# A change to a kernel

A Trainium2 kernel in raw Bass. Each change is traced through the code before it is run; then its result is given, and at the end why.

## The inputs

From the reference program:

~~~python
kernel_name = 'mk_adaln_d1_jaxref_r4_70e246'
_drawn_inputs = setup_inputs
def setup_inputs(seed: int=0):
    np.random.seed(seed)
    _w = jnp.asarray
    def _L0_attn_setup():
        import jax, jax.numpy as jnp
        import numpy as np
        N_HEADS = 16
        D_MODEL = 256
        SEQ_LEN = 512
        BATCH = 4
        key = jax.random.key(seed)
        k1, k2, k3 = jax.random.split(key, 3)
        std = 1.0 / np.sqrt(D_MODEL)
        x = jax.random.normal(k1, (BATCH, SEQ_LEN, D_MODEL), dtype=jnp.float32)
        w_qkv = std * jax.random.normal(k2, (D_MODEL, 3 * D_MODEL), dtype=jnp.float32)
        w_o = std * jax.random.normal(k3, (D_MODEL, D_MODEL), dtype=jnp.float32)
        return {'x': x, 'w_qkv': w_qkv, 'w_o': w_o}
    _L0_attn_in = _L0_attn_setup()
    def _L0_ffn_setup():
        import jax, jax.numpy as jnp
        import numpy as np
        N_EXPERTS = 8
        TOP_K = 2
        D_MODEL = 256
        HIDDEN = 1024
        ROUTED_H = 256
        BATCH, SEQ = (2, 1024)
        key = jax.random.key(seed)
        ks = jax.random.split(key, 8)
        std = 0.02
        return {'x': jax.random.normal(ks[0], (BATCH, SEQ, D_MODEL), dtype=jnp.float32), 'w12': std * jax.random.normal(ks[1], (N_EXPERTS, 2 * ROUTED_H, D_MODEL), dtype=jnp.float32), 'w3': std * jax.random.normal(ks[2], (N_EXPERTS, D_MODEL, ROUTED_H), dtype=jnp.float32), 'shared_w1': std * jax.random.normal(ks[3], (HIDDEN, D_MODEL), dtype=jnp.float32), 'shared_w2': std * jax.random.normal(ks[4], (HIDDEN, D_MODEL), dtype=jnp.float32), 'shared_w3': std * jax.random.normal(ks[5], (D_MODEL, HIDDEN), dtype=jnp.float32), 'router_w': std * jax.random.normal(ks[6], (N_EXPERTS, D_MODEL), dtype=jnp.float32), 'expert_bias': jnp.zeros((N_EXPERTS,), dtype=jnp.float32)}
    _L0_ffn_in = _L0_ffn_setup()
    _L0_c = _w((lambda *s: np.random.randn(*s).astype(np.float32) * 0.05)(8, 256))
    _L0_wmod = _w((lambda *s: np.random.randn(*s).astype(np.float32) * 0.05)(256, 6 * 256) * 256 ** (-0.5))
    _d = {'L0_attn_x': _L0_attn_in['x'], 'L0_attn_w_qkv': _L0_attn_in['w_qkv'], 'L0_attn_w_o': _L0_attn_in['w_o'], 'L0_ffn_w12': _L0_ffn_in['w12'], 'L0_ffn_w3': _L0_ffn_in['w3'], 'L0_ffn_shared_w1': _L0_ffn_in['shared_w1'], 'L0_ffn_shared_w2': _L0_ffn_in['shared_w2'], 'L0_ffn_shared_w3': _L0_ffn_in['shared_w3'], 'L0_ffn_router_w': _L0_ffn_in['router_w'], 'L0_ffn_expert_bias': _L0_ffn_in['expert_bias'], 'L0_c': _L0_c, 'L0_wmod': _L0_wmod}
    _x0 = _d['L0_attn_x']
    _d['L0_attn_x'] = jax.random.normal(jax.random.fold_in(jax.random.key(seed), 1), (8, 1024, 256), dtype=_x0.dtype)
    del _x0
    return _d
def setup_inputs(seed=0):
    import zlib
    import numpy as np
    out = dict(_drawn_inputs(seed))
    spreads = {'L0_ffn_expert_bias': (0.0, 0.8)}
    factors = {'L0_ffn_w12': 8.0,
     'L0_ffn_w3': 8.0,
     'L0_ffn_shared_w1': 6.794,
     'L0_ffn_shared_w2': 6.728,
     'L0_ffn_shared_w3': 6.709,
     'L0_ffn_router_w': 8.0}
    for name, (base, spread) in spreads.items():
        noise = np.random.default_rng([zlib.crc32(name.encode()), seed]).standard_normal(out[name].shape)
        drawn = base * np.exp(spread * noise) if base else spread * noise
        out[name] = jnp.asarray(drawn.astype(out[name].dtype))
    for name, factor in factors.items():
        out[name] = (out[name] * factor).astype(out[name].dtype)
    return out
~~~

## The kernel

This version passes the check below. Parts that the changes do not touch are left out, as marked.

~~~python
from contextlib import ExitStack
import concourse.bass as bass
from concourse import mybir
ALU = mybir.AluOpType
ACT = mybir.ActivationFunctionType
AX = mybir.AxisListType
F32 = mybir.dt.float32
U32 = mybir.dt.uint32
I32 = mybir.dt.int32
BF16 = mybir.dt.bfloat16
F16 = mybir.dt.float16
P = 128
B, T, D = 8, 1024, 256
NH, HD = 16, 16
NT, NF = T // P, D // P
GH = 4
NG = NH // GH
VW = HD + 1
NE, RH, SH = 8, 256, 1024
NS = SH // RH
# ... lines 21 to 29 left out
ROW_HALF = 64
PAIRS = GH // 2
QC = 256
NQ = T // QC
# ... lines 34 to 36 left out
STEPS = NG * NQ
# ... lines 38 to 70 left out
TILES = (FULL_TILES, ALL_TILES - FULL_TILES)
SIX_DONE = (ROUND[0] * T * TOPK + NE * (ROWS - 1)) // ROWS
SCORE_AT, ID_AT = 2 * D, 2 * D + 2 * NE
RW = ID_AT + 2
ORDER = [(r, i) for r in range(2) for i in range(TILES[r])]
W_SCALE = 64.0
W_PART, A_PART = (0, 1, 0), (0, 0, 1)
UW = NF * 2 * RH + 2 * D
# ... lines 79 to 85 stand in the diff
    (55, "ln", 1), (66, "router", 1), (72, "route", 1), (73, "rank", 1), (74, "place", 1), (58, "up", 8), (64, "up", 9),
    (70, "up", 10), (73, "up", 11), (75, "up", 12), (77, "up", 13), (33, "load_x", 1),
)
SPILL = (
# ... lines 90 to 96 stand in the diff
    (52, "ln", 1), (55, "router", 1), (63, "route", 1), (64, "rank", 1), (65, "place", 1), (56, "up", 8), (59, "up", 9),
    (61, "up", 10), (63, "up", 11), (65, "up", 12), (69, "up", 13), (71, "up", 14), (74, "up", 15), (77, "down", 4), (79, "down", 5),
    (33, "load_x", 1),
# ... lines 100 to 110 left out
    at = {}
# ... lines 112 to 128 left out
LAST = (
    (1, "count", 0), (2, "lengths", 0),
    (24, "fetch", 0), (40, "table", 0), (42, "table_rest", 0, 0), (44, "table_rest", 0, 1), (59, "fetch", 1), (63, "fetch", 2), (72, "fetch", 3),
    (77, "first_tiles"), (14, "qk", 2), (34, "qk", 3), (75, "load_x", 0), (70, "load_gates"),
)
SPILL_OF_LAST = (
# ... lines 135 to 141 stand in the diff
    (50, "ln", 1), (56, "router", 1), (58, "route", 1), (68, "rank", 1), (70, "place", 1), (55, "up", 8), (59, "up", 9),
    (64, "up", 10), (68, "up", 11), (70, "up", 12), (77, "up", 13), (22, "load_x", 1), (29, "load_x1"), (32, "spread1", 0), (34, "spread1", 1),
    (37, "norm1"), (44, "turn", 0), (45, "turn", 1), (47, "qk", 0), (60, "qk", 1), (70, "v", 0), (75, "v", 1), (11, "qk", 2), (30, "qk", 3),
    (76, "load_x", 0), (58, "load_gates"),
)
TABLES = {"first": (FIRST,), "second": (SECOND,), "loop": (SPILL, TAIL, HEAD, ALWAYS), "last": (SPILL_OF_LAST, TAIL_OF_LAST, LAST), "end": ()}
# ... lines 148 to 154 stand in the diff
    [], [("var", 0)], [("norm2", 0, 0)], [("norm2", 0, 1)], [("halves", 0), ("op", 1), ("rest", 1)], [("var", 1)], [("ln", 0), ("norm2", 1, 0)],
    [("norm2", 1, 1)], [("router", 0), ("halves", 1)], [("route", 0)], [], [("ln", 1)], [("rank", 0), ("place", 0)], [("router", 1), ("scatter", 0)],
# ... lines 157 to 176 left out
    return sum(is_diag(i) for i in range(t + 1)) if t >= 0 else sum(is_diag(i) for i in range(t + 1 + SLOTS)) - DIAGS
# ... lines 178 to 183 stand in the diff
    units, tail, spill, head = BODY[v]
    out = []
    made = [[] for _ in range(SLOTS + 4)]
    for t in range(SLOTS if units else LAG + 2):
# ... lines 188 to 216 left out
        for e in extra:
# ... lines 218 to 223 stand in the diff
            elif e[0] not in readers:
                out.append(e)
# ... lines 226 to 230 left out
                out += [("max_turn", g)]
# ... lines 232 to 238 stand in the diff
            if i < len(END_TAIL):
# ... lines 240 to 262 left out
BODY = {"first": (True, False, False, True), "second": (True, True, False, True), "loop": (True, True, True, True),
        "last": (True, True, True, False), "end": (False, True, True, False)}
WORK = {v: work(v) for v in BODY}
# ... lines 266 to 274 stand in the diff
RINGED = tuple(READ)
LAST_USES = {("scores", SLOTS - BUFFERS + i): i for i in range(BUFFERS)}
# ... lines 277 to 279 left out
    now, free, owner, took, after = 0, [0] * BUFFERS, list(was), {}, {}
    closed = set(was)
    for kind, *at in WORK[v]:
        for of, reader in READER.items():
# ... lines 284 to 286 left out
        use = use_of((kind, *at))
        if kind in RINGED and use not in took:
# ... lines 289 to 296 left out
        if kind in RINGED and kind not in READER and (kind not in PARTS_OF or at[1] == PARTS_OF[kind] - 1):
# ... lines 298 to 311 left out
def adaln_layer(nc, x, w_qk, w_v, w_o, ffn_w, router_w, bias, c_t, w_mod, out):
# ... lines 313 to 325 left out
    with ExitStack() as ctx:
        def sb(name, shape, dt):
            return ctx.enter_context(nc.sbuf_tensor(name, shape, dt))
        def psum(name, shape, dt):
            return ctx.enter_context(nc.psum_tensor(name, shape, dt))
        def sem(name):
            return ctx.enter_context(nc.semaphore(name))
        arena = sb("arena", [P, 2 * NG * PAIRS * T + ARENA * 2 * GH * QC], F16)
        parts = sb("parts", [P, 2, 2, T], F16)
        rows16 = sb("rows16", [P, NT, RW], F16)
        x_sb = sb("x_sb", [P, NT, D], F32)
        norm = sb("norm", [P, NT, D], F32)
        feat = sb("feat", [P, NF, T], F32)
        feat1 = sb("feat1", [P, NF, T], F32)
        feat_parts = sb("feat_parts", [P, 2, NF, T], F16)
        hidden = sb("hidden", [P, 2, 2 * NS, 512], F16)
        v_sb = sb("v_sb", [P, NT, NH * VW + 16], F32)
        v_last = sb("v_last", [P, NT, GH * HD], F32)
        o_tok = sb("o_tok", [P, NT, D], F32)
        silu_h = sb("silu_h", [P, 2, 512], F32)
# ... lines 346 to 352 stand in the diff
        gates = sb("gates_sb", [P, 4, D], F32)
# ... lines 354 to 364 left out
        bias_sb = sb("bias_sb", [P, NE], F32)
# ... lines 366 to 397 left out
        rows32 = rows16[:, :, :].rearrange("p t n -> p (t n)").bitcast(F32).rearrange("p (t n) -> p t n", t=NT)
        pad_rows = rows32[:, 0:RT, :]
# ... lines 400 to 405 stand in the diff
        wmod_sb = flat[:, 0:NF * 2 * D].rearrange("p (f n) -> p f n", f=NF)
        wmod_rest = feat
# ... lines 408 to 411 left out
        guard = late_mod[:, 4 * D:8 * D].rearrange("p (a m n) -> p a m n", a=2, m=2)
# ... lines 413 to 416 left out
        w_up = [[ffn_sb[:, s, a, 0:NF * 2 * RH].rearrange("p (f n) -> p f n", f=NF) for a in range(2)] for s in range(NS)]
# ... lines 418 to 439 left out
        halves_a = [x[:, 4 * h:4 * h + 4, :] for x in (in_feat, o_tok) for h in range(2)]
# ... lines 441 to 447 stand in the diff
        misc = psum("misc", [P, 512], F32)
        attended = [pv, misc]
        bank_b = [x[:, :].bitcast(F16) for x in bank]
        weights_in, pool_set, gates_stored = sem("weights_in"), sem("pool_set"), sem("gates_stored")
# ... lines 452 to 464 left out
        head_turned, feat1_ready, feat1_low, wv_ready, feat1_whole = sem("head_turned"), sem("feat1_ready"), sem("feat1_low"), sem("wv_ready"), sem("feat1_whole")
# ... lines 466 to 469 left out
        diag_copied, diag_picked, diag_masked, diag_read = sem("diag_copied"), sem("diag_picked"), sem("diag_masked"), sem("diag_read")
# ... lines 471 to 483 stand in the diff
        pads_made, pads_out, table_ready, experts_in = sem("pads_made"), sem("pads_out"), sem("table_ready"), sem("experts_in")
# ... lines 485 to 496 left out
        def past(count):
            return not isinstance(count, int) or count > 0
        def at_unit(b, t):
            return b * SLOTS + (t + 1)
        def at_step(b, n):
            return b * STEPS + (n + 1)
# ... lines 503 to 512 left out
        def at_up(f, k):
            return f * UPS + (k + 1)
# ... lines 515 to 518 left out
        def at_half(f, h):
            return f * 2 + (h + 1)
# ... lines 521 to 526 left out
        ADDED = 16 * RT
# ... lines 528 to 533 stand in the diff
            return bank[USES[v][use]]
# ... lines 535 to 538 left out
        def _(sp):
            def load_x1(hb):
                sp.dma_start(rows[:, :, :], x_v[bass.ds(hb, 1)].rearrange("o p t d -> (o p) t d")).then_inc(x1_in, 16)
            def load_x(b, h):
# ... lines 543 to 560 left out
            def turn_rows(f, v, h):
                sp.wait_ge(row_low, at_half(f, h))
                if v == "second" and h == 0:
                    sp.wait_ge(zeroed, ZEROED)
                if past(f):
                    sp.wait_ge(up_full, at_up(f - 1, 8 * h + 7))
                    sp.wait_ge(router_full, at_half(f - 1, h))
# ... lines 568 to 573 stand in the diff
                g = ((e + 1) * 2 * UW - 1) // (2 * PAIRS * T)
# ... lines 575 to 630 left out
            def batch(b, v):
                f = b - 1
                units, tail, spill, head = BODY[v]
                for kind, *at in WORK[v]:
# ... lines 635 to 642 left out
                            load_share(n + 2)
# ... lines 644 to 649 stand in the diff
                    elif kind == "max_turn":
                        shift(b if at[0] else b + 1, at[0])
                    elif kind == "store":
# ... lines 653 to 656 left out
                        t = slice(4 * (h % 2), 4 * (h % 2) + 4)
# ... lines 658 to 663 stand in the diff
                        sp.wait_ge(zeros_made, 1)
# ... lines 665 to 710 left out
                    elif kind == "gates_out":
                        sp.wait_ge(guard_ready, 1)
                        sp.dma_start(gates_dram, guard[:, :, :, :]).then_inc(gates_stored, 16)
# ... lines 714 to 720 left out
            sp.dma_start(ct_sb, c_t).then_inc(c_in, 16)
# ... lines 722 to 728 stand in the diff
                load_share(n)
# ... lines 730 to 741 left out
        def _(pool):
            gp = nc.gpsimd
# ... lines 744 to 768 left out
            def select_max(b, g, p):
# ... lines 770 to 772 left out
                gp.affine_select(some, some, [[0, 2 * 4], [-1, P]], ALU.is_ge, NEG, 0, 1).then_inc(diag_masked, 1)
            def inverse_std(to, of, minus_half, added, count, done):
                gp.tensor_scalar(of, of, EPS, None, ALU.add).then_inc(added, 1)
                pool.wait_ge(added, count)
                gp.tensor_tensor(to, of, minus_half, ALU.pow).then_inc(done, 1)
            def head_low(hb, v, i):
                pool.wait_ge(feat1_whole, at_half(hb, i))
                pool.wait_ge(feat1_ready, at_half(hb, i))
                gp.tensor_tensor(feat1_parts[:, 1, i, :], whole1(v, i), feat1_parts[:, 0, i, :], ALU.subtract).then_inc(feat1_low, 1)
# ... lines 782 to 784 left out
            def norm2_inverse(f, h):
# ... lines 786 to 791 stand in the diff
                gp.tensor_tensor(rows16[:, t, D:2 * D], norm[:, t, :], rows16[:, t, 0:D], ALU.subtract).then_inc(row_low, 1)
            def row_rest(f, h):
                pool.wait_ge(chosen_ready, at_half(f, h))
                t = slice(4 * h, 4 * h + 4)
                gp.tensor_copy(row_scores[:, t, :], score[:, t, :]).then_inc(row_known, 1)
                gp.tensor_copy(row_ids[:, t, :], ids[:, bass.ds(f, 1), t].rearrange("p o t -> p t o")).then_inc(row_known, 1)
            def scatter(f, m):
# ... lines 799 to 803 left out
                for n in range(2 * m, 2 * m + 2):
                    gp.indirect_dma_start(list_dram, bass.IndirectOffsetOnAxis(ap=slot_now[:, n % TOPK, n // TOPK:n // TOPK + 1], axis=0),
                                          rows32[:, n // TOPK, :], None).then_inc(listed_done, 16)
# ... lines 807 to 832 left out
            def batch(b, v):
                f = b - 1
                units, tail, spill, head = BODY[v]
                for kind, *at in WORK[v]:
# ... lines 837 to 847 left out
                    elif kind == "turn":
# ... lines 849 to 854 stand in the diff
                        make_pads()
# ... lines 856 to 864 left out
                pool.sem_inc(hidden_low, 1)
# ... lines 866 to 871 stand in the diff
            batch(0, "first")
            batch(1, "second")
# ... lines 874 to 878 left out
        def _(act):
            sc = nc.scalar
            act.wait_ge(c_in, 16)
            sc.activation(silu_c.rearrange("p f b -> p (f b)"), ct_sb, ACT.Silu).then_inc(c_ready, 1)
            act.wait_ge(pool_set, POOL_SET)
            def modulate(to, src, f, done):
                sc.activation(to, src, ACT.Identity, bias=mod_col[:, f:f + 1], scale=mod_col[:, 2 + f:3 + f]).then_inc(done, 1)
# ... lines 886 to 923 left out
            def exps(b, v, t):
# ... lines 925 to 931 left out
                sc.activation(to[:, :, lo:QC], of[:, :, lo:QC], ACT.Exp, scale=SCALE / QK_SCALE ** 2).then_inc(exp_done, 1)
            def share(n):
# ... lines 934 to 939 left out
                to = ffn_sb[:, n, 0, :] if n < NS else expert_sb[n % 2][:, 0, :]
# ... lines 941 to 947 stand in the diff
                else:
                    sc.activation(silu_h[:, k % 2, :], of, ACT.Tanh, scale=0.5 / W_SCALE).then_inc(silu_ready, 1)
            def hide(f, v, k):
# ... lines 951 to 957 left out
                act.wait_ge(hidden_ready, at_up(f, k))
                sc.activation(hidden[:, 0, k % 8, :], silu_h[:, k % 2, :], ACT.Copy).then_inc(hidden_high, 1)
            def row_halves(f, v, h):
                if h == 0 or v in ("last", "end"):
                    act.wait_ge(head_turned, at_half(min(f + 1, B - 1), 1) if isinstance(f, int) else at_half(f + 1, 1))
# ... lines 963 to 971 left out
            def tile_silu_of(i, of):
# ... lines 973 to 975 left out
                sc.activation(tile_silu[i % 2].rearrange("p (h n) -> p h n", h=2), of[:, :].rearrange("p (h m n) -> p h m n", h=2, m=2)[:, :, 0, :],
                              ACT.Silu, scale=1.0 / W_SCALE).then_inc(silu_done, 1)
            def tile_hide(i):
# ... lines 979 to 981 left out
                sc.activation(tile_hidden[i % 3][:, 0, :, :].rearrange("p h n -> p (h n)"), tile_silu[i % 2], ACT.Copy).then_inc(tile_high, 1)
            def batch(b, v):
                f = b - 1
                units, tail, spill, head = BODY[v]
                for kind, *at in WORK[v]:
# ... lines 987 to 990 left out
                    elif kind == "raw":
# ... lines 992 to 1007 stand in the diff
                    elif kind == "halves":
# ... lines 1009 to 1039 left out
        def _(dve):
            vec = nc.vector
            count = [0]
            def chain(ins, base):
                count[0] += 1
                ins.then_inc(dve_step, 1)
                dve.wait_ge(dve_step, base + count[0])
# ... lines 1047 to 1060 left out
            def modulated(f, h, part, base):
# ... lines 1062 to 1064 left out
                for t in range(t0, t1):
                    vec.scalar_tensor_tensor(norm[:, t, :], x_sb[:, t, :], mean_var[:, t, 0:1], gates[:, 3, :],
                                             ALU.subtract, ALU.mult).then_inc(dve_step, 1)
# ... lines 1068 to 1075 left out
            def split(hb, v, g):
                dve.wait_ge(part_high, at_group(hb, g))
                vec.scalar_tensor_tensor(parts[:, g % 2, 1, :], buffer_of(v, ("qk", g))[:, :], QK_SCALE / W_SCALE, parts[:, g % 2, 0, :],
# ... lines 1079 to 1084 stand in the diff
                n = NH - GH
                vec.tensor_scalar(to[:, :, 0:n, :], of[:, :, 0:n, :], 1.0 / W_SCALE, None, ALU.mult)
                if v == "start":
                    vec.tensor_scalar(to[:, :, n:, :], of[:, :, n:, :], 1.0 / W_SCALE, None, ALU.mult).then_inc(v_ready, 1)
                else:
                    vec.tensor_scalar(v_last[:, t, :].rearrange("p t (h d) -> p t h d", d=HD), of[:, :, n:, :], 1.0 / W_SCALE, None, ALU.mult).then_inc(v_ready, 1)
# ... lines 1091 to 1095 left out
            def maxima(b, v, g, p):
                nk = MAX_CHUNKS[p % NCH][3]
                dve.wait_ge(max_full, at_max(b, g, p))
                kept(g, p, buffer_of(v, ("max", g, p))[:, :].rearrange("p (s q n) -> p s q n", s=2, n=nk)).then_inc(max_read, 1)
# ... lines 1100 to 1114 left out
            def normalise(b, n, base):
                g, c = n % STEPS // NQ, n % NQ
                dve.wait_ge(out_turned, at_step(b, n))
# ... lines 1118 to 1120 left out
                vec.tensor_tensor(to, o[:, :, 0:HD].rearrange("p (t j) d -> p t j d", j=GH),
                                  l_inv[:, n % 2, :].rearrange("p (t j) -> p t j", j=GH).unsqueeze(3).to_broadcast([P, 2, GH, HD]),
                                  ALU.mult).then_inc(o_ready, 1)
            def mix(f, v, k):
                dve.wait_ge(silu_ready, at_up(f, k))
                s = silu_h[:, k % 2, :]
                vec.scalar_tensor_tensor(s, s, 1.0, buffer_of(v, ("up", k))[:, 0:512], ALU.add, ALU.mult).then_inc(half_mixed, 1)
            def hide(f, v, k):
                if v == "end":
                    dve.wait_ge(silu_ready, at_up(f, k))
                else:
                    dve.wait_ge(half_mixed, at_up(f, k))
                dve.wait_ge(up_full, at_up(f, k))
                s, scale = silu_h[:, k % 2, :], 1.0 / W_SCALE if v == "end" else 0.5 / W_SCALE ** 2
                vec.scalar_tensor_tensor(s, buffer_of(v, ("up", k))[:, 512:1024], scale, s, ALU.mult, ALU.mult).then_inc(hidden_ready, 1)
            def take_down(f, v, k):
                if k % 4 == 0:
# ... lines 1138 to 1140 left out
                vec.tensor_tensor(norm[:, k % NT, :], buffer_of(v, ("down", k))[:, 0:D], x_sb[:, k % NT, :], ALU.add).then_inc(out_ready, 1)
            def rest(f, v, h, base):
# ... lines 1143 to 1146 left out
                dve.wait_ge(op_full, at_half(f, h))
                y = norm[:, 4 * h:4 * h + 4, :]
                vec.tensor_tensor(y, buffer_of(v, ("op", h))[:, :].rearrange("p (t d) -> p t d", d=D),
                                  gates[:, 0, :].unsqueeze(1).to_broadcast([P, 4, D]), ALU.mult).then_inc(op_read, 1)
                dve.wait_ge(op_read, at_half(f, h))
                ins = vec.tensor_tensor(x_sb[:, 4 * h:4 * h + 4, :], x_sb[:, 4 * h:4 * h + 4, :], y, ALU.add)
                ins.then_inc(rest_ready, 1)
            def spread2(f, h, base):
                dve.wait_ge(rest_ready, at_half(f, h))
                spread(base, x_sb, 4 * h, 4 * h + 4, var2_ready)
            def guards(v, base):
# ... lines 1158 to 1169 stand in the diff
                chain(vec.tensor_copy(guard[:, 1, 0, :], mod_rest[:, D:2 * D]), base)
                vec.tensor_scalar(guard[:, 1, 1, :], mod_rest[:, 2 * D:3 * D], 1.0, None, ALU.add).then_inc(guard_ready, 1)
# ... lines 1172 to 1209 left out
            def make_table(r, part, v, base):
                n, first, many = TILES[r], r * TILES[0], NE * (r + 1)
                tmp = table_tmp[r]
                tiles, end, step = (tmp[:, 16 * i:16 * i + many] for i in range(3))
                begin = tmp[:, 48:48 + many + 1]
                index, which, moved = (tmp[:, 72 + n * i:72 + n * (i + 1)] for i in range(3))
                past = table_past[r][:, 0:many * n].rearrange("p (i e) -> p i e", e=many)
# ... lines 1217 to 1295 left out
            def out_end():
                for m in range(OUT_EARLY, 2 * B - 2):
                    make_out(m)
                for h in range(2):
# ... lines 1300 to 1305 left out
                    vec.tensor_tensor(halves_b[c], halves_b[c], gate_row[B - 1].unsqueeze(1).to_broadcast([P, 4, D]), ALU.mult).then_inc(out_made, 1)
            def batch(b, v):
                f = b - 1
                units, tail, spill, head = BODY[v]
# ... lines 1310 to 1314 left out
                for kind, *at in WORK[v]:
# ... lines 1316 to 1318 left out
                        diag_max(b if at[0] else b + 1, *at)
# ... lines 1320 to 1327 stand in the diff
                    elif kind == "var":
# ... lines 1329 to 1353 left out
                    elif kind == "own":
# ... lines 1355 to 1363 stand in the diff
                    elif kind == "spread1":
# ... lines 1365 to 1443 left out
        def _(pe):
            mm = nc.tensor.matmul
# ... lines 1446 to 1455 left out
            def was_read(b, use):
# ... lines 1457 to 1473 left out
                elif kind == "max":
                    of = b if at[0] else b + 1
                    if OF_DIAG[at[1]]:
# ... lines 1477 to 1484 stand in the diff
                    pe.wait_ge(hidden_ready, at_up(b - 1, at[0]))
                elif kind == "down":
# ... lines 1487 to 1493 left out
            def take(b, v, use):
                was, here = AFTER[v][use]
                if was is not None:
                    was_read(b if here else b - 1, was)
                return buffer_of(v, use)
            def turn(to, src, f, ready, need, done):
                for t in range(NT):
                    pe.wait_ge(ready, need(t))
                    last = nc.tensor.transpose(to[:, t * P:(t + 1) * P], src[:, t, f * P:(f + 1) * P], ident[:, :])
                last.then_inc(done, 1)
# ... lines 1504 to 1546 left out
            def scores(b, v, t):
# ... lines 1548 to 1558 left out
            def values(b, u):
# ... lines 1560 to 1566 left out
                if kt == 0:
                    if past(at_step(b, n - 2)):
                        pe.wait_ge(o_ready, at_step(b, n - 2))
# ... lines 1570 to 1578 left out
            def turn_out(b, n):
                pe.wait_ge(raw_ready, at_step(b, n))
                for t in range(QC // P):
# ... lines 1582 to 1594 stand in the diff
                    pe.wait_ge(table_ready, ORDER[i][0] + 1)
# ... lines 1596 to 1619 left out
            def down(f, to, k, i):
# ... lines 1621 to 1626 left out
            def batch(b, v):
                f = b - 1
                units, tail, spill, head = BODY[v]
                for kind, *at in WORK[v]:
# ... lines 1631 to 1636 left out
                    elif kind == "max":
# ... lines 1638 to 1653 stand in the diff
                        to = take(b, v, ("router", h))
                        pe.wait_ge(feat_in[h], (f + 1) * TURNED)
# ... lines 1656 to 1681 left out
                    elif kind == "count":
                        to = take(b, v, ("count", at[0]))
                        pe.wait_ge(carried, 2 * sum(ROUND[:at[0] + 1]))
                        mm(to[:, 0:NE], ones[:, :], carry[:, :], start=True, stop=True).then_inc(count_full, 1)
                    elif kind == "up":
                        k, i = at
                        if i == 0:
                            to = take(b, v, ("up", k))
                            if k % 8 == 0:
                                pe.wait_ge(feat_in[k // 8], (f + 1) * TURNED)
                        up(buffer_of(v, ("up", k)), k % 8 // 2, k // 8 % 2, k % 2, i)
                    elif kind == "down":
                        k, i = at
                        if i == 0:
                            to = take(b, v, ("down", k))
                            pe.wait_ge(hidden_low, at_up(f, 8 * (k // 4) + 9))
# ... lines 1698 to 1735 left out
def kernel(**inputs):
# ... lines 1737 to 1743 left out
    w_v = tight(qkv[:, :, :, :, 2].transpose(1, 0, 2, 3, 4)).reshape(P, NF, D)
    w_o = tight(a["attn_w_o"].reshape(NF, P, D).transpose(1, 0, 2))
    def unit(w1, w2, w3):
        w_up = np.concatenate([w1, w2], 0).reshape(2 * RH, NF, P).transpose(2, 1, 0).reshape(P, -1)
# ... lines 1748 to 1766 left out
~~~

## The check

Each version is built for the chip and then run in the instruction-level simulator with its race detector on. The run must end, and the outputs must be finite and agree with the reference within bounds. A version can fail by a data race, a semaphore race, a deadlock, NaN or inf, wrong values, a read of memory that it has not written, or a refusal by the build. The simulator fills memory that was never written with NaN and refuses most reads of bytes that still belong to an earlier tile.

## Change 1, to the kernel above

~~~diff
--- before.py
+++ after.py
@@ -79,7 +79,7 @@
 UPS = 2 * NS * 2
 DOWNS = NT
 TAIL = (
-    (5, "ot", 0), (7, "ot", 1), (11, "op", 0), (12, "rest", 0), (13, "var", 0), (14, "norm2", 0, 0), (15, "norm2", 0, 1), (17, "halves", 0),
+    (5, "osp", 0), (5, "osp", 1), (6, "osp", 2), (7, "osp", 3), (11, "op", 0), (12, "rest", 0), (13, "var", 0), (14, "norm2", 0, 0), (15, "norm2", 0, 1), (17, "halves", 0),
     (18, "ln", 0), (20, "router", 0), (21, "route", 0), (23, "rank", 0), (24, "place", 0), (21, "up", 0), (24, "up", 1),
     (27, "up", 2), (30, "up", 3), (32, "up", 4), (35, "up", 5), (37, "up", 6), (44, "up", 7), (48, "down", 0), (52, "down", 1), (55, "down", 2),
     (56, "down", 3), (61, "store", 0), (37, "op", 1), (38, "rest", 1), (47, "var", 1), (51, "norm2", 1, 0), (53, "norm2", 1, 1), (54, "halves", 1),
@@ -90,7 +90,7 @@
     (4, "up", -2), (12, "up", -1), (15, "down", -4), (17, "down", -3), (18, "down", -2), (19, "down", -1), (27, "store", -1),
 )
 TAIL_OF_LAST = (
-    (5, "ot", 0), (6, "ot", 1), (11, "op", 0), (12, "rest", 0), (14, "var", 0), (16, "norm2", 0, 0), (17, "norm2", 0, 1), (18, "halves", 0),
+    (5, "osp", 0), (5, "osp", 1), (6, "osp", 2), (6, "osp", 3), (11, "op", 0), (12, "rest", 0), (14, "var", 0), (16, "norm2", 0, 0), (17, "norm2", 0, 1), (18, "halves", 0),
     (20, "ln", 0), (29, "router", 0), (34, "route", 0), (36, "rank", 0), (37, "place", 0), (24, "up", 0), (28, "up", 1),
     (30, "up", 2), (33, "up", 3), (35, "up", 4), (38, "up", 5), (41, "up", 6), (43, "up", 7), (46, "down", 0), (51, "down", 1), (53, "down", 2),
     (54, "down", 3), (66, "store", 0), (37, "op", 1), (38, "rest", 1), (39, "var", 1), (41, "norm2", 1, 0), (45, "norm2", 1, 1), (50, "halves", 1),
@@ -135,7 +135,7 @@
     (4, "up", -2), (12, "up", -1), (15, "down", -4), (17, "down", -3), (18, "down", -2), (19, "down", -1), (27, "store", -1),
 )
 SECOND = (
-    (6, "ot", 0), (6, "ot", 1), (8, "op", 0), (9, "rest", 0), (10, "var", 0), (11, "norm2", 0, 0), (13, "norm2", 0, 1), (14, "halves", 0),
+    (6, "osp", 0), (6, "osp", 1), (6, "osp", 2), (6, "osp", 3), (8, "op", 0), (9, "rest", 0), (10, "var", 0), (11, "norm2", 0, 0), (13, "norm2", 0, 1), (14, "halves", 0),
     (16, "ln", 0), (18, "router", 0), (19, "route", 0), (22, "rank", 0), (23, "place", 0), (21, "up", 0), (24, "up", 1),
     (26, "up", 2), (30, "up", 3), (32, "up", 4), (34, "up", 5), (36, "up", 6), (38, "up", 7), (42, "down", 0), (43, "down", 1), (46, "down", 2),
     (50, "down", 3), (56, "store", 0), (33, "op", 1), (34, "rest", 1), (41, "var", 1), (42, "norm2", 1, 0), (45, "norm2", 1, 1), (47, "halves", 1),
@@ -148,7 +148,7 @@
 TABLES = {v: tuple(by_slot(x) for x in tables) for v, tables in TABLES.items()}
 END_BEGIN = [
     [("fetch", 4), ("fetch", 5), ("fetch", 6), ("fetch", 7)],
-    [("down", -2)], [("ot", 0), ("ot", 1)], [("down", -1)], [("store", -1), ("load_x", 1)], [("op", 0), ("rest", 0)],
+    [("down", -2)], [("osp", 0), ("osp", 1), ("osp", 2), ("osp", 3)], [("down", -1)], [("store", -1), ("load_x", 1)], [("op", 0), ("rest", 0)],
     [("xr", 0), ("xr", 1), ("tup", 0), ("tlo", 0)], [("xr", 2), ("tup", 1), ("tlo", 1)],
 ]
 END_TAIL = [
@@ -178,6 +178,8 @@
 def end_of(n):
     return STEP_END[n] if n >= 0 else STEP_END[n + STEPS] - SLOTS
 PARTS_OF = {"up": 6, "down": 3}
+AFTER_PART = {(False, "up", 5): lambda k: [("silu", k), ("mix", k), ("hide", k)],
+              (True, "up", 5): lambda k: [("silu", k), ("hide", k)]}
 def tile_step(i):
     return [("xr", i + 3)] * (i + 3 < ALL_TILES) + [("tup", i + 2)] * (i + 2 < ALL_TILES) + [("ty", i)] + [("tlo", i + 2)] * (i + 2 < ALL_TILES)
 def work(v):
@@ -218,6 +220,7 @@
             if e[0] in PARTS_OF:
                 for x in range(PARTS_OF[e[0]]):
                     out.append((*e, x))
+                    out += AFTER_PART.get((v == "end", e[0], x), lambda k: [])(e[1])
                     if x == 1:
                         out += maxes[1:]
                         maxes = maxes[:1]
@@ -232,7 +235,9 @@
     if not units:
         def put(items):
             for e in items:
-                out.extend([(*e, x) for x in range(PARTS_OF[e[0]])] if e[0] in PARTS_OF else [e])
+                for x in range(PARTS_OF.get(e[0], 1)):
+                    out.append((*e, x) if e[0] in PARTS_OF else e)
+                    out.extend(AFTER_PART.get((v == "end", e[0], x), lambda k: [])(e[-1]))
         for items in END_BEGIN:
             put(items)
         for i in range(ALL_TILES):
@@ -266,9 +271,9 @@
 WORK["start"] = [("turn", 0), ("turn", 1), ("qk", 0), ("qk", 1), ("v", 0), ("v", 1)]
 WORK["start"] += [("max", 0, p) for p in range(MAXES)] + [("max_turn", 0)]
 BUFFERS = 3
-BUSY = {"scores": 4, "values": 8, "max": 5, "up": 6, "down": 13, "op": 46, "ot": 14, "router": 9, "turn": 14,
+BUSY = {"scores": 4, "values": 8, "max": 5, "up": 6, "down": 13, "op": 46, "router": 9, "turn": 14,
         "qk": 46, "v": 46, "turn_out": 5, "max_turn": 8, "rank": 4, "count": 1, "mods": 60, "tup": 28, "ty": 15}
-READ = {"scores": 15, "max": 18, "up": 13, "down": 7, "op": 17, "ot": 15, "router": 6, "turn": 17,
+READ = {"scores": 15, "max": 18, "up": 13, "down": 7, "op": 17, "router": 6, "turn": 17,
         "qk": 30, "v": 17, "max_turn": 14, "rank": 6, "count": 4, "mods": 16, "tup": 18, "ty": 9}
 READ_MASKED = 18
 READER = {"op": "rest", "rank": "place", "count": "lengths"}
@@ -346,7 +351,7 @@
         o_raw = sb("o_raw", [P, 2, QC], F32)
         wqk_sb = sb("wqk_sb", [P, 2, NG, NF, P], F16)
         wv_sb = sb("wv_sb", [P, 2, NF, D], F16)
-        wo_sb = sb("wo_sb", [P, NF, D], F32)
+        wo_sb = sb("wo_sb", [P, 2, NF, D], F16)
         rw_sb = sb("rw_sb", [P, 2, NF, NE], F16)
         ffn_sb = sb("ffn_sb", [P, NS, 2, UW], F16)
         shift_rows = sb("shift_rows", [SHIFT * GH, T], F16)
@@ -400,6 +405,8 @@
         wqk_in = flat[:, 3072:4096].rearrange("p (g f n) -> p g f n", g=NG, f=NF)
         wv_in = flat[:, 1024:1024 + NF * D].rearrange("p (f n) -> p f n", f=NF)
         feat1_parts = feat1[:, :, :].rearrange("p f n -> p (f n)").bitcast(F16).rearrange("p (a f n) -> p a f n", a=2, f=NF)
+        wo_in = v_last[:, :, :].rearrange("p t d -> p (t d)").rearrange("p (f n) -> p f n", f=NF)
+        o_feat = feat[:, :, :].rearrange("p f n -> p (f n)").bitcast(F16).rearrange("p (a f n) -> p a f n", a=2, f=NF)
         rw_in = flat[:, 7424:7424 + NF * NE].rearrange("p (f n) -> p f n", f=NF)
         ct_sb = score[:, 0:NF * B // NE, :].rearrange("p t e -> p (t e)")
         silu_c = choice[:, 0:NF * B // NE, :].rearrange("p t e -> p (t e)").rearrange("p (f b) -> p f b", f=NF)
@@ -441,7 +448,7 @@
         halves_b = [x[:, 4 * h:4 * h + 4, :] for x in (in_v, rows) for h in range(2)]
         gate_parts = ((wqk_sb[:, :, :, :, :].rearrange("p a g f n -> p (a g f n)").bitcast(F32), 0, 4),
                       (wv_sb[:, :, :, :].rearrange("p a f n -> p (a f n)").bitcast(F32), 4, 2),
-                      (wo_sb[:, :, :].rearrange("p f n -> p (f n)"), 6, 2))
+                      (wo_sb[:, :, :, :].rearrange("p a f n -> p (a f n)").bitcast(F32), 6, 2))
         gate_row = [to[:, n * D:(n + 1) * D] for to, _, many in gate_parts for n in range(many)]
         bank = [psum(f"bank{i}", [P, 1024], F32) for i in range(BUFFERS)]
         pv = psum("pv", [P, 512], F32)
@@ -471,13 +478,15 @@
         rows_ready, shift_in = sem("rows_ready"), sem("shift_in")
         att_full, exp_done, masked, values_done = sem("att_full"), sem("exp_done"), sem("masked"), sem("values_done")
         raw_ready, out_turned, o_ready = sem("raw_ready"), sem("out_turned"), sem("o_ready")
-        ot_full, ot_ready, op_full, op_read, rest_ready = sem("ot_full"), sem("ot_ready"), sem("op_full"), sem("op_read"), sem("rest_ready")
+        o_high, o_low, wo_ready = sem("o_high"), sem("o_low"), sem("wo_ready")
+        o_in = [sem(f"o_in{h}") for h in range(2)]
+        op_full, op_read, rest_ready = sem("op_full"), sem("op_read"), sem("rest_ready")
         row_high, row_low, row_known = sem("row_high"), sem("row_low"), sem("row_known")
         feat_in = [sem(f"feat_in{h}") for h in range(2)]
         router_full, score_ready, chosen_ready = sem("router_full"), sem("score_ready"), sem("chosen_ready")
         rank_full, slots_ready, carried, count_full, count_read = (sem(n) for n in ("rank_full", "slots_ready", "carried", "count_full", "count_read"))
         listed_done = sem("listed_done")
-        up_half, up_full, silu_ready, half_mixed, hidden_ready = (sem(n) for n in ("up_half", "up_full", "silu_ready", "half_mixed", "hidden_ready"))
+        up_full, silu_ready, half_mixed, hidden_ready = (sem(n) for n in ("up_full", "silu_ready", "half_mixed", "hidden_ready"))
         hidden_high, hidden_low = sem("hidden_high"), sem("hidden_low")
         down_full, out_ready = sem("down_full"), sem("out_ready")
         gb_stored, zeros_made, zeroed = sem("gb_stored"), sem("zeros_made"), sem("zeroed")
@@ -528,6 +537,7 @@
         STACK = 16 * 4 * len(Q_PART)
         SHIFTED = 16 * 2
         TURNED = 16 * 4
+        O_SPLIT = NQ
         PADS_OUT = 16 * (NE + 1)
         LISTED = 16 * TOPK * NT // 2
         def buffer_of(v, use):
@@ -568,6 +578,14 @@
                 for t in range(4 * h, 4 * h + 4):
                     sp.dma_start_transpose(feat_parts[:, :, :, t * P:(t + 1) * P].rearrange("p a f n -> p (a f) n"),
                                            rows16[:, t, 0:2 * D]).then_inc(feat_in[h], 16)
+            def turn_o(f, c):
+                sp.wait_ge(o_low, f * O_SPLIT + c + 1)
+                sp.wait_ge(feat1_low, at_half(min(f + 1, B - 1), 1))
+                if past(f):
+                    sp.wait_ge(op_full, at_half(f - 1, 1))
+                for t in range(2 * c, 2 * c + 2):
+                    sp.dma_start_transpose(o_feat[:, :, :, t * P:(t + 1) * P].rearrange("p a f n -> p (a f) n"),
+                                           rows16[:, t, 0:2 * D]).then_inc(o_in[c // 2], 16)
             def list_rows(row, n=ROWS):
                 return list_dram[bass.ds(row, n), :].rearrange("(t p) d -> p t d", p=P)
             def fetch(e):
@@ -644,6 +662,7 @@
                     elif kind == "load_x1":
                         if tail:
                             sp.wait_ge(listed_done, at_half(f, 0) * LISTED)
+                            sp.wait_ge(o_in[1], b * TURNED)
                         else:
                             sp.wait_ge(head_turned, at_half(b, 1))
                         load_x1(b + 1)
@@ -658,6 +677,8 @@
                         sp.dma_start(base_v[bass.ds(f + h // 2, 1)].rearrange("o p t d -> (o p) t d")[:, t, :], norm[:, t, :]).then_inc(part_done, 16)
                     elif kind == "ln":
                         turn_rows(f, v, at[0])
+                    elif kind == "osp":
+                        turn_o(f, at[0])
                     elif kind == "fetch":
                         fetch(at[0])
                     elif kind == "zero":
@@ -722,7 +743,7 @@
             load_x1(0)
             sp.dma_start(wmod_sb, w_mod[:, :, 0:2 * D]).then_inc(mod_in, 16)
             sp.dma_start(wqk_in, w_qk).then_inc(qk_in, 16)
-            for dst, src in ((wv_in, w_v), (wo_sb[:, :, :], w_o), (rw_in, router_w), (bias_sb[:, :], bias)):
+            for dst, src in ((wv_in, w_v), (wo_in, w_o), (rw_in, router_w), (bias_sb[:, :], bias)):
                 sp.dma_start(dst, src).then_inc(weights_in, 16)
             sp.dma_start(wmod_rest[:, :, :], w_mod[:, :, 2 * D:6 * D]).then_inc(mod_rest_in, 16)
             for n in range(2):
@@ -786,6 +807,17 @@
                 pool.wait_ge(var2_ready, at_half(f, h))
                 t = slice(4 * h, 4 * h + 4)
                 inverse_std(rstd[:, 0, t], mean_var[:, t, 1], root[:, t], eps2_added, at_half(f, h), inv2_ready)
+            def split_wo():
+                pool.wait_ge(weights_in, 16 * 4)
+                gp.tensor_scalar(wo_in, wo_in, W_SCALE, None, ALU.mult).then_inc(wo_ready, 1)
+                pool.wait_ge(wo_ready, 1)
+                gp.tensor_copy(wo_sb[:, 0, :, :], wo_in).then_inc(wo_ready, 1)
+                pool.wait_ge(wo_ready, 2)
+                gp.tensor_tensor(wo_sb[:, 1, :, :], wo_in, wo_sb[:, 0, :, :], ALU.subtract).then_inc(wo_ready, 1)
+            def o_rest(f, c):
+                pool.wait_ge(o_high, f * O_SPLIT + c + 1)
+                t = slice(2 * c, 2 * c + 2)
+                gp.tensor_tensor(rows16[:, t, D:2 * D], o_tok[:, t, :], rows16[:, t, 0:D], ALU.subtract).then_inc(o_low, 1)
             def row_halves(f, h):
                 pool.wait_ge(row_high, at_half(f, h))
                 t = slice(4 * h, 4 * h + 4)
@@ -849,6 +881,8 @@
                         head_low(b + 1, v, at[0])
                     elif kind == "halves":
                         row_halves(f, at[0])
+                    elif kind == "osp":
+                        o_rest(f, at[0])
                     elif kind == "route":
                         row_rest(f, at[0])
                     elif kind == "pads":
@@ -866,6 +900,7 @@
             norm1_inverse(0)
             pool.wait_ge(wv_ready, 1)
             gp.memset(zeros, 0.0).then_inc(zeros_made, 1)
+            split_wo()
             for p in range(MAXES):
                 if OF_DIAG[p]:
                     select_max(0, 0, p)
@@ -941,7 +976,7 @@
                 sc.activation(to, stage[n % 2], ACT.Copy, scale=W_SCALE).then_inc(w_high, 1)
             def silu(f, v, k):
                 act.wait_ge(hidden_low, at_up(f, k))
-                act.wait_ge(up_half, at_up(f, k))
+                act.wait_ge(up_full, at_up(f, k))
                 of = buffer_of(v, ("up", k))[:, 0:512]
                 if v == "end":
                     sc.activation(silu_h[:, k % 2, :], of, ACT.Silu, scale=1.0 / W_SCALE).then_inc(silu_ready, 1)
@@ -992,16 +1027,19 @@
                         raw_copy(b, at[0])
                     elif kind == "max_turn":
                         shift_copy(b if at[0] else b + 1, v, at[0])
-                    elif kind == "ot":
-                        act.wait_ge(ot_full, at_half(f, at[0]))
-                        act.wait_ge(feat1_low, at_half(min(b, B - 1), 1))
-                        sc.activation(feat[:, at[0], :], buffer_of(v, ("ot", at[0]))[:, :], ACT.Copy).then_inc(ot_ready, 1)
+                    elif kind == "osp":
+                        c = at[0]
+                        act.wait_ge(o_ready, at_step(f, STEPS - NQ + c))
+                        act.wait_ge(head_turned, at_half(min(b, B - 1), 1))
+                        if past(f):
+                            act.wait_ge(listed_done, at_half(f - 1, 1) * LISTED)
+                        sc.activation(rows16[:, 2 * c:2 * c + 2, 0:D], o_tok[:, 2 * c:2 * c + 2, :], ACT.Copy).then_inc(o_high, 1)
                     elif kind == "router":
                         h = at[0]
                         act.wait_ge(router_full, at_half(f, h))
                         sc.activation(score[:, 4 * h:4 * h + 4, :].rearrange("p t e -> p (t e)"), buffer_of(v, ("router", h))[:, 0:4 * NE],
                                       ACT.Exp, scale=-1.0 / W_SCALE).then_inc(score_ready, 1)
-                    elif kind == "up" and at[1] == len(W_PART) - 1:
+                    elif kind == "silu":
                         silu(f, v, at[0])
                     elif kind == "hid":
                         hide(f, v, at[0])
@@ -1079,6 +1117,8 @@
                                          ALU.mult, ALU.subtract).then_inc(part_low, 1)
             def take_v(hb, v, h):
                 dve.wait_ge(v_full, at_half(hb, h))
+                if v == "first":
+                    dve.wait_ge(wo_ready, 3)
                 t = slice(4 * h, 4 * h + 4)
                 to = v_sb[:, t, 0:NH * VW].rearrange("p t (h d) -> p t h d", d=VW)[:, :, :, 0:HD]
                 of = buffer_of(v, ("v", h))[:, :].rearrange("p (t h d) -> p t h d", t=4, d=HD)
@@ -1158,12 +1198,12 @@
                 dve.wait_ge(mods_full, 1)
                 vec.tensor_copy(mod_rest, buffer_of(v, ("mods",))[0:B, :]).then_inc(mods_read, 1)
                 dve.wait_ge(mods_read, 1)
-                for m, idx in ((0, 0), (1, 3)):
+                for m, idx, size in ((0, 0, 1.0 / W_SCALE), (1, 3, 1.0)):
                     g = mod_rest[:, idx * D:(idx + 1) * D]
-                    chain(vec.tensor_scalar(guard[:, 0, m, :], g, 0.0, 2.0, ALU.is_ge, ALU.mult), base)
+                    chain(vec.tensor_scalar(guard[:, 0, m, :], g, 0.0, 2.0 * size, ALU.is_ge, ALU.mult), base)
                     vec.scalar_tensor_tensor(guard[:, 1, m, :], g, -1.0, g, ALU.mult, ALU.max).then_inc(dve_step, 1)
                     count[0] += 1
-                    chain(vec.tensor_scalar(guard[:, 0, m, :], guard[:, 0, m, :], -1.0, None, ALU.add), base)
+                    chain(vec.tensor_scalar(guard[:, 0, m, :], guard[:, 0, m, :], -size, None, ALU.add), base)
                     chain(vec.scalar_tensor_tensor(guard[:, 0, m, :], guard[:, 1, m, :], 0.25, guard[:, 0, m, :], ALU.max, ALU.mult), base)
                 chain(vec.tensor_scalar(gb_sb, guard[:, 0, 1, :], 1.0 / W_SCALE, None, ALU.mult), base)
                 chain(vec.reciprocal(guard[:, 0, 1, :], gb_sb), base)
@@ -1320,8 +1360,8 @@
                     elif kind == "shifts":
                         shifts(b if at[0] else b + 1, at[0], base)
                     elif kind == "normalise":
-                        if at[0] == 0 and tail:
-                            dve.wait_ge(ot_full, at_half(f, 1))
+                        if 0 <= at[0] < O_SPLIT and tail:
+                            dve.wait_ge(o_low, f * O_SPLIT + at[0] + 1)
                         normalise(b, at[0], base)
                     elif kind == "rest":
                         rest(f, v, at[0], base)
@@ -1355,9 +1395,9 @@
                         own(at[0])
                     elif kind == "out_end":
                         out_end()
-                    elif kind == "up" and at[1] == len(W_PART) and v != "end":
+                    elif kind == "mix":
                         mix(f, v, at[0])
-                    elif kind == "up" and at[1] == PARTS_OF["up"] - 1:
+                    elif kind == "hide":
                         hide(f, v, at[0])
                     elif kind == "down" and at[1] == PARTS_OF["down"] - 1:
                         take_down(f, v, at[0])
@@ -1477,8 +1517,6 @@
                         pe.wait_ge(diag_copied, at_diag(of, *at))
                     else:
                         pe.wait_ge(max_read, at_plain(of, *at))
-                elif kind == "ot":
-                    pe.wait_ge(ot_ready, at_half(b - 1, at[0]))
                 elif kind == "op":
                     pe.wait_ge(op_read, at_half(b - 1, at[0]))
                 elif kind == "up":
@@ -1582,13 +1620,16 @@
                     last = nc.tensor.transpose(attended[n % 2][:, QC + t * P:QC + (t + 1) * P], o_raw[:, n % 2, t * P:(t + 1) * P], ident[:, :])
                 last.then_inc(out_turned, 1)
             def up(to, s, c, h, x):
-                m, i = x // len(W_PART), x % len(W_PART)
-                for f in range(NF):
-                    last = mm(to[:, 512 * m:512 * m + 512], w_up[s][W_PART[i]][:, f, m * RH + h * P:m * RH + (h + 1) * P],
-                              feat_parts[:, A_PART[i], f, c * 512:(c + 1) * 512],
-                              start=(i == 0 and f == 0), stop=(i == len(W_PART) - 1 and f == NF - 1))
-                if i == len(W_PART) - 1:
-                    last.then_inc(up_full if m else up_half, 1)
+                i, f = x // NF, x % NF
+                for turn in range(2):
+                    for m in ((0, 1), (0, 1))[turn]:
+                        half = m ^ turn
+                        r = slice(ROW_HALF * half, ROW_HALF * half + ROW_HALF)
+                        last = mm(to[:, 512 * m:512 * m + 512], w_up[s][W_PART[i]][r, f, m * RH + h * P:m * RH + (h + 1) * P],
+                                  feat_parts[r, A_PART[i], f, c * 512:(c + 1) * 512],
+                                  start=(x == 0 and turn == 0), stop=(x == PARTS_OF["up"] - 1 and turn == 1))
+                if x == PARTS_OF["up"] - 1:
+                    last.then_inc(up_full, 1)
             expert = {}
             def know_expert(i):
                 if ORDER[i][1] == 0:
@@ -1638,16 +1679,17 @@
                         max_rows(b, v, *at)
                     elif kind == "max_turn":
                         max_turn(b, v, at[0])
-                    elif kind == "ot":
-                        turn(take(b, v, ("ot", at[0])), o_tok, at[0], o_ready, lambda t: at_step(f, STEPS - 1), ot_full)
                     elif kind == "op":
                         h = at[0]
                         to = take(b, v, ("op", h))
-                        pe.wait_ge(ot_ready, at_half(f, 1))
+                        pe.wait_ge(o_in[h], (f + 1) * TURNED)
+                        if v == "second":
+                            pe.wait_ge(wo_ready, 3)
                         for t in range(4):
-                            for i in range(NF):
-                                last = mm(to[:, t * D:(t + 1) * D], feat[:, i, (4 * h + t) * P:(4 * h + t + 1) * P], wo_sb[:, i, :],
-                                          start=(i == 0), stop=(i == NF - 1))
+                            for x in range(len(W_PART)):
+                                for i in range(NF):
+                                    last = mm(to[:, t * D:(t + 1) * D], o_feat[:, A_PART[x], i, (4 * h + t) * P:(4 * h + t + 1) * P],
+                                              wo_sb[:, W_PART[x], i, :], start=(x == 0 and i == 0), stop=(x == len(W_PART) - 1 and i == NF - 1))
                         last.then_inc(op_full, 1)
                     elif kind == "router":
                         h = at[0]
~~~

### Trace

1. Hunks in order.
 - Tables TAIL, TAIL_OF_LAST, SECOND, END_BEGIN: two `ot` items become four `osp` items.
 - AFTER_PART and `put`: emit `silu`, `mix`, `hide` after part 5 of `up`.
 - BUSY/READ: lose `ot`.
 - `wo_sb`: becomes [P,2,NF,D] F16. New views are `wo_in` on `v_last` and `o_feat` on `feat`; the `gate_parts` view changes.
 - Semaphores: `ot_full`, `ot_ready`, `up_half` go; `o_high`, `o_low`, `wo_ready`, `o_in[2]` come.
 - SP: `turn_o`, an added wait in `load_x1`, and w_o now lands in `wo_in`.
 - Pool: `split_wo`, `o_rest`. ACT: `osp`, and `silu` waits `up_full`.
 - DVE: `wo_ready` wait in `take_v`, guard scale, `normalise` waits, `mix`/`hide` kinds.
 - PE: `up` in row halves, `op` from three products.

2. Sizes. `wo_sb` was 2*256*4 = 2048 B and is now 2*2*256*2 = 2048 B. `wo_in` needs 512 fp32, and `v_last` has 8*64 = 512. `o_feat` is 2*2*1024*2 = 8192 B, and `feat` is 2*1024*4 = 8192 B. The `gate_parts` bitcast gives 512 fp32, two rows of 256. Net semaphores rise by two. Nothing grows in SBUF.

3. Does `wo_in` hold w_o when split, and is it free before `v_last` is written? SP loads it under `weights_in`, and Pool waits for 64, the sum of four loads, so no partial count is used. Pool scales it, waits 1, copies the high part, waits 2, subtracts to the low part, count 3. The first `v_last` write is `take_v` in a version other than "start". In "first" it waits `wo_ready` 3. PE waits 3 in "second", its first `op`. All operands are SBUF, legal for GpSimd. Closed.

4. Scale. `op` now yields 64 times the old product. In `guards`, m=0 has size 1/64: (g>=0)*2/64 - 1/64 = ±1/64, then times max(|g|,0.25). `rest` multiplies by `gates[:, 0, :]`, so the factor cancels. For m=1 size is 1.0 as before. The pairs W_PART (0,1,0), A_PART (0,0,1) give hh, lh, hl, a 2^-22-order loss. Values hold.

5. `rows16` for o. ACT osp writes columns 0:D of two tiles per c; Pool writes D:2D after `o_high`. Earlier owners are the scatters of f-1 and x1 of batch b. ACT waits `listed_done` at 2(f-1)+2 halves times 128, and `head_turned` for b. Pool waits through `o_high`. Later owners: `row_halves(f,h)` follows norm2(h), rest(h), op_full(h), and `op` waits `o_in[h]` (f+1)*64. Each c adds 2*16 = 32 to `o_in[c//2]`, so 64 per half per batch: c=0,1 to [0], c=2,3 to [1]. The total 64 means all four transposes landed. At f=0 the wait is 64, at f=7 it is 512. `load_x1` waits `o_in[1]` b*64 = (f+1)*64; half 0 follows through `listed_done` of f half 0. Closed for those owners.

6. Is another owner of `rows16` missed at f=0? `pad_rows` is `rows32[:, 0:RT, :]`, written by `make_pads` and sent under `pads_out`. The osp branch names no `pads_out` wait. The placement of "pads", and the waits around it, are in omitted lines. This stays an unresolved risk, not a finding.

7. `o_feat` bytes. `turn_o` waits `o_low` f*4+c+1, `feat1_low` for b, and `op_full` of f-1. `feat1_low` at that count closes the whole-feature readers, as the former ACT write relied on. At f=0 the wmod readers on PE precede the values matmuls that lead to `o_ready`, if `mods` stands in "first"; its slot is not printed. `min(f + 1, B - 1)` on a loop value has the same form as the earlier `min(b, B - 1)`, but `row_halves` guards such a `min` by type. How the value compares is not shown; a small doubt remains. The transposes all go on SP, one stream, so the Trainium skill's DMA page on two transposing streams is not met.

8. `o_tok` reuse. `normalise(b,n)` for n=0..3 waits `o_low` f*4+n+1; n=4 onward follows on DVE. ACT reads before `o_high`, which Pool waits before `o_low`. Cycle check: osp c needs o steps 12+c, all of which the former PE `ot` 0 already needed at slot 5 or 6. Nothing ahead in the DVE stream needs a later osp. `listed_done` of f-1 half 1 needs scatters of place 1, at slot 65 to 74 of the previous batch; the exact scatter slots are not printed.

9. SiLU chain. PE part 5 increments `up_full` once; `silu` waits it at the same count, then DVE `mix` waits `silu_ready`, `hide` waits `half_mixed` (or `silu_ready` in "end"). Emission follows ("up",k,5), so each reader comes after its producer in WORK. For k=-2 the item carries -2 and `at_up(f,-2)` = f*16-1, consistent. In `put`, `e[-1]` for ("up",k) is k. `was_read` for `up` waits `hidden_ready`, after both banks were read.

10. `up` order. For x, i=x//2, f=x%2 covers 0..5. Issue order per x is (m0, rows 0-63), (m1, rows 64-127), (m0, 64-127), (m1, 0-63). `start` holds on x=0, turn 0, once per bank; the second row half then accumulates. `stop` is on x=5, turn 1. Both banks belong to one buffer, 512 fp32 each.

11. Do different row tiles write one bank at once? The Trainium skill's PSUM page calls that a collision. The second m0 matmul uses rows 64-127, busy with the m1 matmul that started after the first m0; it cannot stream until that ends. The second m1 overlaps only with the m0 before it, in another bank. At the next x, m0 on rows 0-63 waits behind m1 on rows 0-63, and m1 on rows 64-127 starts after that. By the TensorE page matmuls start and complete in program order, so same-bank writes from different row tiles are always separated by a matmul on the shared rows. The odd `((0, 1), (0, 1))[turn]` gives exactly this; an order (1, 0) would put two m1 writes side by side.

12. Weighing. No fault is certain on the printed lines. The riskiest new access is the pair of row tiles accumulating into one bank, closed by the turn order of `for m in ((0, 1), (0, 1))[turn]`. The remaining doubt is a race on `rows16` with the pads at f=0, whose waits are unprinted. The forecast is a pass.

Verdict before the run: it passes the check (chance of passing: 66 in 100).

### Result

The version failed with a data race.

~~~text
PsumBankConflict: PSUM bank conflict (core 0): PE WRITE(bank0) and the earlier PE WRITE(bank0) both use PSUM bank 0, partitions 0-31, and nothing orders them: the earlier instruction is PE instruction #1599 and engine PE is only synchronized with PE instructions through #1582. PSUM collision: two Tensor Engine matmuls from different row tiles (stationary operands at SBUF partitions 0 and 64, tiling mode 64x128) write the same PSUM bank quadrant (partitions 0-127 and 0-127) without ordering. The PE array runs different row tiles of one tiling mode concurrently; on trn2 this is NRT error 1004 (PSUM_COLLISION) at 4 or more fp32 columns per matmul and silently wrong sums at 1-2 columns.
Prior Instruction I-17484 :  PE Matmult wait:S[feat_in0]>=64 out=[dt.float32@bank0_set:[[1024, 128], [1, 512]]] in=[dt.float16@feat_parts_set:[[4096, 64], [1, 512]], dt.float16@ffn_sb_set:[[12288, 64], [1, 128]]] start_tensor_calc=True stop_tensor_calc=False tile_size=(64, 128) tile_position=(0, 0) 
Current Instruction I-17486 :  PE Matmult out=[dt.float32@bank0_set:[[1024, 128], [1, 512]]] in=[dt.float16@feat_parts_set+262144:[[4096, 64], [1, 512]], dt.float16@ffn_sb_set+786432:[[12288, 64], [1, 128]]] start_tensor_calc=False stop_tensor_calc=False tile_size=(64, 128) tile_position=(64, 0) 
~~~

## Trying a fix

The message names two writes of bank 0 by `up`. I-17484 has `tile_position=(0, 0)` and `start_tensor_calc=True`: x=0, turn 0, m=0, rows 0-63. I-17486 has (64, 0) and no start: x=0, turn 1, m=0, rows 64-127. The m=1 matmul issued between them does not order I-17486 behind I-17484; PE is synchronized only through #1582, and the earlier write is #1599. Step 11 took issue order for this ordering. The change's `half = m ^ turn` and `r` set it off, and bank 1 has the same slip. A repair needs one row tile per bank, or a completion wait or an explicit drain at each crossing. The buffer has only two banks, so full-height matmuls supply it without new counts. The printed `op` already contracts all 128 rows.

~~~diff
--- before.py
+++ after.py
@@ -1622,11 +1622,8 @@
             def up(to, s, c, h, x):
                 i, f = x // NF, x % NF
-                for turn in range(2):
-                    for m in ((0, 1), (0, 1))[turn]:
-                        half = m ^ turn
-                        r = slice(ROW_HALF * half, ROW_HALF * half + ROW_HALF)
-                        last = mm(to[:, 512 * m:512 * m + 512], w_up[s][W_PART[i]][r, f, m * RH + h * P:m * RH + (h + 1) * P],
-                                  feat_parts[r, A_PART[i], f, c * 512:(c + 1) * 512],
-                                  start=(x == 0 and turn == 0), stop=(x == PARTS_OF["up"] - 1 and turn == 1))
+                for m in range(2):
+                    last = mm(to[:, 512 * m:512 * m + 512], w_up[s][W_PART[i]][:, f, m * RH + h * P:m * RH + (h + 1) * P],
+                              feat_parts[:, A_PART[i], f, c * 512:(c + 1) * 512],
+                              start=(x == 0), stop=(x == PARTS_OF["up"] - 1))
                 if x == PARTS_OF["up"] - 1:
                     last.then_inc(up_full, 1)
~~~

Each part now issues one 128-row matmul per bank, so no two row tiles of `up` share a bank. Six parts still cover three products by two feature blocks; `start` clears each bank once at x=0, and the last m=1 matmul raises `up_full` once, after m=0 in program order. No semaphore or space total changes. The remaining risk is a later fault hidden by this one, chiefly around `rows16` and the pads, whose lines are left out. A pass is likelier than not. Chance of passing: 80 in 100.

The patched version passed the check.

The pass confirms that full-height matmuls in `up` remove the conflict, in the simulator only; the patched version was not run on a chip. The fault is cured, with no wait added. Given up is the row-half split of `up`, and with it the overlap of its two row tiles; the six parts, the single `up_full` increment and the three-product `op` stay. The run tests the whole patched program, so it proves no other hunk alone.

## Why change 1 failed

The Trainium skill's PSUM page decides the case: different row tiles may not access one bank at the same time, and software must synchronize them. Before the change, `up` contracted all 128 rows, so it had no row tiles to order.

The skill reports such collisions measured on trn2. The run was in the simulator, so it does not show whether this pair, with one matmul on the later rows between, overlaps on a chip.

The trace in hindsight. Step 11 went wrong. It reached the right lines and the right rule, then closed them with "same-bank writes from different row tiles are always separated by a matmul on the shared rows". It took start and completion order as synchronization.

The PSUM page it cited puts the duty on software. The TensorE page shows different row tiles starting about 4 ns apart and one matmul's drain overlapping the next one's fill. `up` prints no `pe.wait_ge` between `turn` 0 and `turn` 1, so the requirement was visibly unmet.

Step 12 repeated the error by naming the turn order as the line that closes the risk. The doubts of steps 6 and 7, about the pads and the `min`, are on lines the patched version keeps, and no failure was reported there.

To carry over. When matmuls from different row tiles of one tiling mode write the same quadrants of one PSUM bank, whether or not they accumulate, look for a wait on the completion of the earlier write, or an explicit drain, before the later one; a matmul on the same rows in between does not replace it.
